# A change to a kernel

A Trainium2 kernel in raw Bass. Each change is traced through the code before it is run; then its result is given, and at the end why.

## The inputs

From the reference program:

~~~python
kernel_name = 'mk_decoder_postln_d1_seqx_r8_2a3434'
~~~

The reference program's inputs, by name, type and shape:

~~~text
x: float32 [4, 256, 256]
ctx_2048: float32 [4, 512, 256]
mask_BxS2_bk0: bool [4, 512]
L0_attn_Wq: float32 [2048, 256]
L0_attn_Wk: float32 [2048, 256]
L0_attn_Wv: float32 [2048, 256]
L0_attn_Wg: float32 [2048, 256]
L0_attn_Wo: float32 [256, 2048]
L0_attn_Ws1: float32 [16, 256]
L0_attn_Ws2: float32 [1024, 16]
L0_attn_bs2: float32 [1024]
L0_attn_g_norm_weight: float32 [128]
L0_ffn_router_weight: float32 [256]
L0_ffn_router_bias: float32 [1]
L0_ffn_w1: float32 [256, 1024]
L0_ffn_b1: float32 [1024]
L0_ffn_w2: float32 [1024, 256]
L0_ffn_b2: float32 [256]
~~~

## The kernel

This version passes the check below. Parts that the changes do not touch are left out, as marked.

~~~python
import numpy as np
import concourse.bass as bass
from concourse import mybir
from contextlib import ExitStack
F32 = mybir.dt.float32
F32R = mybir.dt.float32r
U8 = mybir.dt.uint8
I32 = mybir.dt.int32
ALU = mybir.AluOpType
ACT = mybir.ActivationFunctionType
AX = mybir.AxisListType.X
B, T, D = 4, 256, 256
H, DK, M, R = 16, 128, 64, 16
S2 = 512
DFF = 1024
P = 128
KT = D // P
TT = T // P
PAIRS = H // 2
UNITS = PAIRS * B
# ... lines 21 to 24 left out
NEG = -1e30
C_COS, C_SIN, C_TRI, C_ID, C_ONES, C_ONECOL, C_HALF, C_END = 0, 256, 512, 640, 768, 896, 897, 905
V_GN, V_B1, V_RW, V_RB, V_B2, V_END = 0, 1, 9, 265, 266, 522
W_QK, W_S, W_END = 1024, KT * 1024, KT * 1024 + 128
def decoder_layer(nc, x_tok, x_feat, w_pairs, wo_pairs, ws1, consts, vectors, ctx_feat, ctx_tok,
                  mask, w1, w2, out):
    ctx = ExitStack()
    with ctx:
        def sb(name, shape, dt=F32):
            return ctx.enter_context(nc.sbuf_tensor(name, shape, dt))
        def sem(name):
            return ctx.enter_context(nc.semaphore(name))
        con = sb("con", [P, C_END])
        vec = sb("vec", [P, V_END])
# ... lines 39 to 42 left out
        ones = con[:, C_ONES:C_ONES + P]
# ... lines 44 to 46 left out
        s1 = sb("s1", [P, B * T], F32R)
# ... lines 48 to 89 left out
        mrow = sb("mrow", [1, B, S2 // 4], I32)
        mneg = sb("mneg", [1, B, S2], F32R)
        mval = sb("mval", [1, B])
        valid = sb("valid", [P, B])
        one_r = sb("one_r", [1, P], F32R)
        w1raw = sb("w1raw", [P, KT, DFF])
        w1h, w1l = wh, wl
        w2s = sb("w2s", [P, FT, D])
        halfrb = sb("halfrb", [P, 1])
        bn1, bn2, bn3 = (sb(n, [P, TT, 6]) for n in ("bn1", "bn2", "bn3"))
        st1, st2, st3 = (sb(n, [P, 5, TT]) for n in ("st1", "st2", "st3"))
        mean1, var1, root1 = (sb(n, [P, B, TT]) for n in ("mean1", "var1", "root1"))
# ... lines 102 to 115 left out
        hT = w1raw[:, :, :].rearrange("p k (f t) -> p (k f) t", t=T)
        yb = sb("yb", [P, TT, D])
        res = sb("res", [P, B, TT, D])
        ps = ctx.enter_context(nc.psum_tensor("ps", [P, 8, 512], F32))
        ps_q, ps_k, ps_c = ps[:, 0, :], ps[:, 1, :], ps[:, 1, 0:256]
        ps_vg, ps_o, ps_wo = ps[:, 2:4, :], ps[:, 2, :], ps[:, 3, :]
        ps_aw = ps[:, 4:6, 0:384]
        ps_s, ps_p, ps_qet = ps[:, 4, 0:256], ps[:, 6, 0:256], ps[:, 6, 0:256]
# ... lines 124 to 130 stand in the diff
        ws1_hi, ws1_ok, s1_mm, s1_full, s1_ok = (sem(n) for n in ("ws1_hi", "ws1_ok", "s1_mm", "s1_full", "s1_ok"))
        s1_cp = sem("s1_cp")
        pe_q, pe_k, pe_s, pe_vg, pe_est, pe_c, pe_a, pe_p, pe_qet, pe_w2, pe_o, pe_ogt, pe_wo = (
            sem("pe_" + n) for n in ("q", "k", "s", "vg", "est", "c", "a", "p", "qet", "w2", "o", "ogt", "wo"))
        ac_swq, ac_swk, ac_at, ac_ogh, ac_es, ac_exp, ac_val, ac_qet, ac_th, ac_est, ac_wt, ac_sq = (
            sem("ac_" + n) for n in ("swq", "swk", "at", "ogh", "es", "exp", "val", "qet", "th", "est", "wt", "sq"))
        ve_ss, ve_zs, ve_ze, ve_at, ve_og, ve_qcos, ve_kcos, ve_ok, ve_mx, ve_sc, ve_ogl, ve_qsin = (
            sem("ve_" + n) for n in ("ss", "zs", "ze", "at", "og", "qcos", "kcos", "ok", "mx", "sc", "ogl", "qsin"))
        ve_sum, ve_gate, ve_enz, ve_wt, ve_acc = (sem("ve_" + n) for n in ("sum", "gate", "enz", "wt", "acc"))
        po_rstd, po_okm, po_qe, po_ksin, po_qr, po_kr = (
# ... lines 141 to 148 stand in the diff
        t_pT, t_pTs = sem("t_pT"), (sem("t_pTs0"), sem("t_pTs1"))
        t_pinv, t_pval, t_r, t_x2p, t_bn2, t_st2, t_mean2, t_var2, t_root2, t_x2 = (
            sem("t_" + n) for n in ("pinv", "pval", "r", "x2p", "bn2", "st2", "mean2", "var2", "root2", "x2"))
        t_x2T, t_x2h, t_x2l, t_rprod, t_rz, t_rt, t_rw = (sem("t_" + n) for n in ("x2T", "x2h", "x2l", "rprod", "rz", "rt", "rw"))
        t_h, t_gelu = sem("t_h"), sem("t_gelu")
        t_y, t_yb, t_x3, t_bn3, t_st3, t_mean3, t_var3, t_root3, t_out = (
            sem("t_" + n) for n in ("y", "yb", "x3", "bn3", "st3", "mean3", "var3", "root3", "out"))
# ... lines 156 to 160 left out
        S1_CHUNKS = ((6, slice(0, T)), (6, slice(T, 2 * T)), (7, slice(2 * T, 4 * T)))
# ... lines 162 to 173 left out
        def is_last(u):
            return isinstance(u, int) and u == UNITS - 1
        def is_first(u):
            return isinstance(u, int) and u == 0
        def has_next_pair(p):
            return not (isinstance(p, int) and p == PAIRS - 1)
        with nc.Block() as block:
            @block.sync
            def _(sp):
                by_tile = w_pairs[0][:, 0:W_S].rearrange("p (k c) -> p k c", k=KT)
                sp.dma_start(xraw[:, :, 0:T], x_feat[:, :, 0:T]).then_inc(ld_xf, 16)
                sp.dma_start(raw_tiles[:, :, 0:512], by_tile[:, :, 0:512]).then_inc(ld_w, 16)
# ... lines 186 to 191 stand in the diff
                sp.dma_start(woraw[:, :, :], wo_pairs[0]).then_inc(ld_wo, 16)
                sp.dma_start(acc[:, :, :], x_tok).then_inc(ld_xt, 16)
                sp.wait_ge(x_ok, 2)
# ... lines 195 to 201 stand in the diff
                    sp.wait_ge(w_qk, i)
                    sp.wait_ge(w_vg, i)
                    sp.wait_ge(w_s, i)
                    sp.dma_start(wraw[:, :], w_pairs[bass.ds(i, 1)].rearrange("a p c -> (a p) c")).then_inc(ld_w, 16)
                    sp.wait_ge(w_wo, i)
                    sp.dma_start(woraw[:, :, :], wo_pairs[bass.ds(i, 1)].rearrange("a p h d -> (a p) h d")).then_inc(ld_wo, 16)
                for b in range(B):
                    sp.wait_ge(t_out, b + 1)
                    sp.dma_start(out[:, b, :, :], res[:, b, :, :]).then_inc(stored, 16)
                sp.wait_ge(stored, 16 * B)
            @block.tensor
            def _(pe):
# ... lines 214 to 218 left out
                def project_qk(n, p, b):
# ... lines 220 to 223 left out
                    cols = slice(b * T, (b + 1) * T)
                    for m in range(4):
                        if m == 2:
                            after(pe, ve_kcos, n)
                            after(pe, ac_swk, n)
                            after(pe, ve_enz, n)
                        o = (ps_q if m < 2 else ps_k)[:, (m % 2) * T:(m % 2 + 1) * T]
                        f = slice(m * P, (m + 1) * P)
# ... lines 232 to 234 left out
                    mm.then_inc(pe_k, 1)
# ... lines 236 to 322 left out
                def project_out(u, p, b):
# ... lines 324 to 327 left out
                    if not is_last(u):
                        if isinstance(u, int) and u == UNITS - 2:
# ... lines 330 to 341 left out
                def slot_inner(c):
                    bank, t = S1_CHUNKS[c]
                    passes(ps[:, bank, 0:t.stop - t.start], [(ws1h[:, k, :], ws1l[:, k, :], xh[:, k, t], xl[:, k, t]) for k in range(KT)]).then_inc(s1_mm, 1)
                pe.wait_ge(x_ok, 1)
# ... lines 346 to 365 stand in the diff
                        pe.wait_ge(ve_qcos, UNITS)
                    else:
                        pe.wait_ge(t_prob, TT * b)
                    for tt in range(TT):
                        for k in range(KT):
                            mm = pe.transpose(ps[:, 0, (tt * KT + k) * P:(tt * KT + k + 1) * P], acc[:, b * TT + tt, k * P:(k + 1) * P], ident)
                    mm.then_inc(t_x1T, 1)
# ... lines 373 to 384 stand in the diff
                    for k in range(KT):
                        mm = pe.matmul(o, x1T[:, tt, k, :], ctxf[:, b, k, :], start=False, stop=(k == KT - 1))
                    mm.then_inc(t_sc, 1)
                def turn_memory(b):
                    pe.wait_ge(t_prob, TT * b + TT)
                    if b == 0:
                        pe.wait_ge(ve_acc, UNITS - 1)
                        pe.wait_ge(ve_wt, 2 * UNITS)
                    elif b == 1:
                        pe.wait_ge(ve_acc, UNITS)
                    for tt in range(TT):
                        for m in range(MT):
                            mm = pe.transpose(ps[:, 3 + tt, m * P:(m + 1) * P], prob[:, tt, m * P:(m + 1) * P], ident)
                    mm.then_inc(t_pT, 1)
                def readout(b):
                    for tt in range(TT):
# ... lines 401 to 403 left out
                        for m in range(MT):
                            mm = pe.matmul(ps[:, 5, tt * D:(tt + 1) * D], probT[:, tt, m, :], ctxt[:, b, m, :], start=(m == 0), stop=(m == MT - 1))
                    mm.then_inc(t_r, 1)
                def turn_x2(b):
                    pe.wait_ge(t_x2, b + 1)
                    for k in range(KT):
                        for tt in range(TT):
                            mm = pe.transpose(ps[:, 6, (k * TT + tt) * P:(k * TT + tt + 1) * P], acc[:, b * TT + tt, k * P:(k + 1) * P], ident)
                    mm.then_inc(t_x2T, 1)
# ... lines 413 to 419 stand in the diff
                        after(pe, t_gelu, FT * b + f - 2 if f > 2 else FT * b)
                        c = slice(f * P, (f + 1) * P)
                        passes(ps[:, H_BANK[f % 3], 0:T], [(w1h[:, k, c], w1l[:, k, c], x2h[:, k, :, :].rearrange("p a t -> p (a t)"),
                               x2l[:, k, :, :].rearrange("p a t -> p (a t)")) for k in range(KT)]).then_inc(t_h, 1)
                def down(b):
# ... lines 425 to 427 left out
                    else:
                        pe.wait_ge(t_prob, TT * B)
                    for tt in range(TT):
                        for f in range(FT):
                            mm = pe.matmul(ps[:, Y_BANK[b], tt * D:(tt + 1) * D], hT[:, f, tt * P:(tt + 1) * P], w2s[:, f, :], start=(f == 0), stop=(f == FT - 1))
                    mm.then_inc(t_y, 1)
                def step(u, p, b):
                    nb = (b + 1) % B
# ... lines 436 to 442 stand in the diff
                    slot_scores(u)
                    if not is_first(u):
                        turn_outputs(u - 1)
# ... lines 446 to 451 stand in the diff
                    if is_last(u):
                        memory_scores(0, 1)
                    else:
                        slot_sums(u + 1)
                    token_weights(u, b)
                    if not is_first(u):
# ... lines 458 to 463 left out
                turn_outputs(UNITS - 1)
                memory_scores(1, 0)
                memory_scores(1, 1)
                project_out(UNITS - 1, PAIRS - 1, B - 1)
# ... lines 468 to 485 left out
            def _(act):
                def copy(o, i):
                    return act.activation(o, i, ACT.Copy)
                def swap(n, src, dst, done, ready, used):
# ... lines 490 to 492 left out
                    copy(dst[64:128, :], src[0:64, :]).then_inc(done, 1)
# ... lines 494 to 497 left out
                def values(n, b):
                    act.wait_ge(pe_vg, n + 1)
                    after(act, pe_o, n - 1)
                    copy(val[:, b % 2, :, :], ps_vg[:, :, 0:256]).then_inc(ac_val, 1)
# ... lines 502 to 505 left out
                def slots_turned(n, b):
                    act.wait_ge(pe_est, n + 1)
                    after(act, pe_w2, n - 1)
                    copy(esT[:, b % 2, :], ps_est).then_inc(ac_est, 1)
                def off_diagonal(u, dst, ready, used, done):
                    after(act, used, u)
                    for h in range(2):
                        act.wait_ge(ready, 2 * u + h + 1)
                        copy(dst[:, h, P:T], ps_aw[:, h, P:T]).then_inc(done, 1)
# ... lines 515 to 518 left out
                def outputs_turned(u):
                    act.wait_ge(pe_ogt, u + 1)
                    after(act, pe_wo, u)
                    copy(ogh[:, :, :], ps_ogt.rearrange("p (a d) -> p a d", a=4)).then_inc(ac_ogh, 1)
                def split_qk(p):
                    act.wait_ge(ld_w, 16 * p + 16)
                    after(act, pe_k, 4 * p)
                    copy(wh[:, :, 0:512], raw_tiles[:, :, 0:512]).then_inc(w_hi, 1)
                def split_vg(p):
                    after(act, pe_vg, 4 * p)
                    copy(wh[:, :, 512:1024], raw_tiles[:, :, 512:1024]).then_inc(wv_hi, 1)
                    after(act, pe_s, 4 * p)
                    copy(ws2[:, :], wraw[:, W_S:W_END]).then_inc(ws_hi, 1)
                def split_wo(p):
                    act.wait_ge(ld_wo, 16 * p + 16)
                    after(act, pe_wo, 4 * p)
                    act.activation(woh[:, :, :], woraw[:, :, :], ACT.Copy, scale=gn[:, 0:1]).then_inc(wo_hi, 1)
                def inner_full(c):
                    bank, t = S1_CHUNKS[c]
                    act.wait_ge(s1_mm, c + 1)
                    act.activation(s1_raw[:, t], ps[:, bank, 0:t.stop - t.start], ACT.Identity,
# ... lines 540 to 542 left out
                copy(ws1h, ws1_raw).then_inc(ws1_hi, 1)
                act.wait_ge(ld_wv0, 32)
                split_vg(0)
                act.wait_ge(ld_xr, 16)
                copy(xh[:, :, T:B * T], xraw[:, :, T:B * T]).then_inc(x_hi, 1)
                swap(0, ps_q, swq, ac_swq, pe_q, ve_qsin)
                act.wait_ge(ld_con, 16)
                inner_full(0)
                act.wait_ge(s1_full, 1)
                copy(s1[:, 0:T], s1_raw[:, 0:T]).then_inc(s1_cp, 1)
                swap(0, ps_k, swk, ac_swk, ve_kcos, po_ksin)
                values(0, 0)
                tanh_gate(0)
                exp_slots(0)
                slots_turned(0, 0)
                inner_full(1)
# ... lines 559 to 566 stand in the diff
                    act.activation(prob[:, tt, :], ps[:, SCORE_BANK[tt], :], ACT.Exp, bias=nmax[:, b, tt:tt + 1],
                                   scale=float(D) ** -0.5, accum_out=psums[:, b, tt:tt + 1]).then_inc(t_prob, 1)
                def memory_turned(b):
                    act.wait_ge(t_pT, b + 1)
                    after(act, t_r, b)
                    copy(probT[:, 0, :, :], ps[:, 3, :].rearrange("p (m t) -> p m t", m=MT)).then_inc(t_pTs[0], 1)
                def x2_turned(b):
                    act.wait_ge(t_x2T, b + 1)
                    after(act, t_h, FT * b)
                    copy(x2h, ps[:, 6, :].rearrange("p (k a t) -> p k a t", k=KT, a=TT)).then_inc(t_x2h, 1)
                def gelu(b):
                    act.wait_ge(t_rz, b + 1)
                    act.activation(rt[:, b, :], rz[:, b, :], ACT.Tanh, bias=halfrb[:, 0:1], scale=0.5).then_inc(t_rt, 1)
                    for f in range(FT):
# ... lines 581 to 583 left out
                        act.activation(hT[:, f, :], ps[:, H_BANK[f % 3], 0:T], ACT.Gelu_apprx_tanh,
                                       bias=vec[:, V_B1 + f:V_B1 + f + 1]).then_inc(t_gelu, 1)
                def step(u, p, b):
                    nb = (b + 1) % B
                    if not is_first(u):
# ... lines 589 to 593 left out
                    if not is_first(u):
# ... lines 595 to 605 left out
                    copy(qeT[:, :], ps_qet).then_inc(ac_qet, 1)
# ... lines 607 to 611 left out
                    if b == 2 and has_next_pair(p):
                        split_qk(p + 1)
                    off_diagonal(u, wt, pe_w2, pe_o, ac_wt)
                    if is_last(u):
# ... lines 616 to 634 stand in the diff
                x2_turned(1)
                gelu(1)
                exp_memory(2, 0)
                exp_memory(2, 1)
# ... lines 639 to 647 left out
            def _(ve):
# ... lines 649 to 657 left out
                def times_cos(n, src, dst, ready, used, done):
                    ve.wait_ge(ready, n + 1)
                    after(ve, used, n)
                    ve.tensor_tensor(heads(dst[:, :]), heads(src), cos2, ALU.mult).then_inc(done, 1)
                def q_times_sin(n):
                    ve.wait_ge(ac_swq, n + 1)
                    after(ve, po_qr, n)
                    ve.tensor_tensor(heads(qsin[:, :]), heads(swq[:, :]), sin2, ALU.mult).then_inc(ve_qsin, 1)
                def causal(u, dst, ready, used, done):
                    after(ve, used, u)
                    for h in range(2):
                        ve.wait_ge(ready, 2 * u + h + 1)
                        ve.tensor_tensor(diag(dst[:, h, :]), diag(ps_aw[:, h, :]), tri2, ALU.mult).then_inc(done, 1)
# ... lines 671 to 674 left out
                def gates(n, b):
                    ve.wait_ge(ac_th, n + 1)
                    ve.scalar_tensor_tensor(out=gate[:, b % 2, :, :], in0=th[:, :, :], scalar=1.0,
                                            in1=ps_vg[:, :, 256:512], op0=ALU.add, op1=ALU.mult).then_inc(ve_gate, 1)
                def inverse_sums(n):
                    ve.wait_ge(pe_c, n + 1)
                    after(ve, po_qe, n)
                    ve.reciprocal(enz[:, :], ps_c).then_inc(ve_enz, 1)
                def mean_square(u):
                    ve.wait_ge(ac_sq, u + 1)
                    after(ve, ve_ze, u)
                    ve.tensor_reduce(ss[:, :], sq[:, :, :], AX, ALU.add).then_inc(ve_ss, 1)
                    ve.wait_ge(ve_sum, u + 1)
                    ve.scalar_tensor_tensor(out=zs[:, :], in0=sume[:, :], scalar=EPS, in1=sume[:, :],
                                            op0=ALU.mult, op1=ALU.mult).then_inc(ve_zs, 1)
# ... lines 690 to 692 left out
                    ve.scalar_tensor_tensor(out=ze[:, :], in0=ss[:, :], scalar=1.0 / DK, in1=zs[:, :],
                                            op0=ALU.mult, op1=ALU.add).then_inc(ve_ze, 1)
                def gated(u, b):
# ... lines 696 to 698 left out
                    for g in range(4):
                        mm = ve.scalar_tensor_tensor(
                            out=og[:, g, :], in0=ps_o[:, g * P:(g + 1) * P], scalar=rstd[:, g:g + 1],
                            in1=gate[:, b % 2, g // 2, (g % 2) * DK:(g % 2 + 1) * DK], op0=ALU.mult, op1=ALU.mult)
                    mm.then_inc(ve_og, 1)
                def low_outputs(u):
                    ve.wait_ge(ac_ogh, u + 1)
                    after(ve, pe_wo, u)
                    ve.tensor_tensor(ogl[:, :, :], ps_ogt.rearrange("p (a d) -> p a d", a=4), ogh[:, :, :].bitcast(F32), ALU.subtract).then_inc(ve_ogl, 1)
                def accumulate(u, b):
# ... lines 709 to 711 left out
                    ve.tensor_tensor(a, ps_wo.rearrange("p (a d) -> p a d", a=TT), a, ALU.add).then_inc(ve_acc, 1)
                def low_qk(p):
                    ve.wait_ge(w_hi, p + 1)
                    ve.tensor_tensor(wl[:, :, 0:512], raw_tiles[:, :, 0:512],
                                     wh[:, :, 0:512].bitcast(F32), ALU.subtract).then_inc(w_qk, 1)
                def low_ws2(p):
                    ve.wait_ge(ws_hi, p + 1)
                    ve.tensor_tensor(ws2[64:128, :], wraw[64:128, W_S:W_END], ws2[64:128, :].bitcast(F32), ALU.subtract).then_inc(w_s, 1)
                def low_wo(p):
                    ve.wait_ge(wo_hi, p + 1)
                    ve.scalar_tensor_tensor(out=wol[:, :, :], in0=woraw[:, :, :], scalar=gn[:, 0:1], in1=woh[:, :, :].bitcast(F32),
                                            op0=ALU.mult, op1=ALU.subtract).then_inc(w_wo, 1)
                def low_inner(t, n):
                    ve.wait_ge(s1_cp, n)
                    for q in (32, 96):
                        ins = ve.tensor_tensor(s1[q:q + 32, t], s1_raw[q:q + 32, t], s1[q:q + 32, t].bitcast(F32), ALU.subtract)
                    ins.then_inc(s1_ok, 1)
                def low_x(t):
                    ve.tensor_tensor(xl[:, :, t], xraw[:, :, t], xh[:, :, t].bitcast(F32), ALU.subtract).then_inc(x_ok, 1)
                ve.wait_ge(ld_xf, 16)
                ve.tensor_copy(xh[:, :, 0:T], xraw[:, :, 0:T]).then_inc(x0_hi, 1)
                ve.wait_ge(x0_hi, 1)
                low_x(slice(0, T))
                low_qk(0)
# ... lines 736 to 757 stand in the diff
                    ins.then_inc(s_bn, 1)
                    ve.wait_ge(s_bn, b + 1)
                    ve.tensor_tensor(st[:, 0, :], bn[:, :, 1], bn[:, :, 4], ALU.add)
                    ve.tensor_tensor(st[:, 1, :], bn[:, :, 1], bn[:, :, 4], ALU.subtract)
                    ve.tensor_tensor(st[:, 2, :], bn[:, :, 2], bn[:, :, 5], ALU.add).then_inc(s_st, 1)
                    ve.wait_ge(s_st, b + 1)
                    ve.tensor_scalar(mean[:, b, :], st[:, 0, :], 0.5, None, ALU.mult)
                    ve.scalar_tensor_tensor(out=st[:, 3, :], in0=st[:, 1, :], scalar=0.25, in1=st[:, 1, :], op0=ALU.mult, op1=ALU.mult)
                    ve.tensor_scalar(st[:, 4, :], st[:, 2, :], 1.0 / D, eps, ALU.mult, ALU.add).then_inc(s_mean, 1)
                    ve.wait_ge(s_mean, b + 1)
                    ve.tensor_tensor(var[:, b, :], st[:, 3, :], st[:, 4, :], ALU.add).then_inc(s_var, 1)
                def normalise(b, dst, mean, root, s_root, s_out):
                    ve.wait_ge(s_root, b + 1)
                    for tt in range(TT):
                        ins = ve.tensor_scalar(dst(tt), acc[:, b * TT + tt, :], mean[:, b, tt:tt + 1], root[:, b, tt:tt + 1], ALU.subtract, ALU.mult)
                    ins.then_inc(s_out, 1)
                def in_place(b):
                    return lambda tt: acc[:, b * TT + tt, :]
                def moments_x1(b):
                    ve.wait_ge(ve_acc, UNITS - B + b + 1)
# ... lines 778 to 790 stand in the diff
                    ve.tensor_copy(x1T[:, :, :, :], ps[:, 0, :].rearrange("p (a k t) -> p a k t", a=TT, k=KT)).then_inc(t_x1Ts, 1)
                def max_memory(b, tt):
                    ve.wait_ge(t_sc, TT * b + tt + 1)
                    ve.tensor_reduce(smax[:, b, tt:tt + 1], ps[:, SCORE_BANK[tt], :], AX, ALU.max).then_inc(t_max, 1)
                    ve.wait_ge(t_max, TT * b + tt + 1)
                    ve.tensor_scalar(nmax[:, b, tt:tt + 1], smax[:, b, tt:tt + 1], -float(D) ** -0.5, None, ALU.mult).then_inc(t_nmax, 1)
                def memory_turned(b):
                    ve.wait_ge(t_pT, b + 1)
                    after(ve, t_r, b)
                    ve.tensor_copy(probT[:, 1, :, :], ps[:, 4, :].rearrange("p (m t) -> p m t", m=MT)).then_inc(t_pTs[1], 1)
                    ve.wait_ge(t_prob, TT * b + TT)
                    ve.reciprocal(pinv[:, b, :], psums[:, b, :]).then_inc(t_pinv, 1)
                    ve.wait_ge(t_pinv, b + 1)
                    ve.tensor_scalar(pval[:, b, :], pinv[:, b, :], valid[:, b:b + 1], None, ALU.mult).then_inc(t_pval, 1)
                def add_memory(b):
                    ve.wait_ge(t_r, b + 1)
                    ve.wait_ge(t_pval, b + 1)
                    for tt in range(TT):
                        ins = ve.scalar_tensor_tensor(out=acc[:, b * TT + tt, :], in0=ps[:, 5, tt * D:(tt + 1) * D], scalar=pval[:, b, tt:tt + 1],
                                                      in1=acc[:, b * TT + tt, :], op0=ALU.mult, op1=ALU.add)
# ... lines 811 to 815 left out
                def router(b):
                    ve.wait_ge(t_x2, b + 1)
                    ve.tensor_tensor(rprod[:, :, :], acc[:, b * TT:(b + 1) * TT, :], vec[:, V_RW:V_RW + D].unsqueeze(1).broadcast_to([P, TT, D]), ALU.mult).then_inc(t_rprod, 1)
                    ve.wait_ge(t_rprod, b + 1)
                    ve.tensor_reduce(rz[:, b, :], rprod[:, :, :], AX, ALU.add).then_inc(t_rz, 1)
                def low_x2(b):
                    ve.wait_ge(t_x2h, b + 1)
                    after(ve, t_h, FT * b)
                    ve.tensor_tensor(x2l, ps[:, 6, :].rearrange("p (k a t) -> p k a t", k=KT, a=TT), x2h.bitcast(F32),
                                     ALU.subtract).then_inc(t_x2l, 1)
                def add_ffn(b):
                    ve.wait_ge(t_rt, b + 1)
                    ve.tensor_scalar(rw[:, b, :], rt[:, b, :], 0.25, 0.25, ALU.mult, ALU.add).then_inc(t_rw, 1)
                    ve.wait_ge(t_y, b + 1)
                    b2 = vec[:, V_B2:V_B2 + D].unsqueeze(1).broadcast_to([P, TT, D])
                    ve.tensor_tensor(yb[:, :, :], ps[:, Y_BANK[b], :].rearrange("p (a d) -> p a d", a=TT), b2, ALU.add).then_inc(t_yb, 1)
                    ve.wait_ge(t_yb, b + 1)
                    ve.wait_ge(t_rw, b + 1)
                    for tt in range(TT):
                        ins = ve.scalar_tensor_tensor(out=acc[:, b * TT + tt, :], in0=yb[:, tt, :], scalar=rw[:, b, tt:tt + 1], in1=acc[:, b * TT + tt, :],
                                                      op0=ALU.mult, op1=ALU.add)
# ... lines 837 to 839 left out
                def norm_out(b):
                    normalise(b, lambda tt: res[:, b, tt, :], mean3, root3, t_root3, t_out)
                def step(u, p, b):
                    nb = (b + 1) % B
# ... lines 844 to 855 stand in the diff
                    ve.wait_ge(pe_p, u + 1)
                    ve.wait_ge(ve_enz, u + 1)
                    after(ve, po_okm, u)
                    ve.tensor_tensor(ok[:, :], ps_p, enz[:, :], ALU.mult).then_inc(ve_ok, 1)
                    ve.wait_ge(ve_ok, u + 1)
                    ve.tensor_reduce(mx[:, :], groups(ok[:, :]), AX, ALU.max).then_inc(ve_mx, 1)
                    if not is_last(u):
                        clip(u + 1)
                    if not is_first(u):
                        low_outputs(u - 1)
                    if not is_last(u):
                        q_times_sin(u + 1)
# ... lines 868 to 873 stand in the diff
                        gates(u + 1, nb)
                    causal(u, wt, ac_wt, pe_o, ve_wt)
                    if not is_last(u):
                        inverse_sums(u + 1)
                    else:
                        max_memory(0, 1)
                    if b == 2 and has_next_pair(p):
                        low_qk(p + 1)
# ... lines 882 to 899 stand in the diff
                add_memory(0)
                low_outputs(UNITS - 1)
                max_memory(1, 0)
                norm_x2(0)
# ... lines 904 to 906 left out
                accumulate(UNITS - 1, B - 1)
                moments_x1(3)
                norm_x1(2)
                norm_x1(3)
# ... lines 911 to 931 left out
            def _(po):
                sin2 = sin.unsqueeze(1).broadcast_to([P, 2, T])
                def rotate(n):
                    po.wait_ge(ac_swk, n + 1)
                    after(po, po_kr, n)
                    po.tensor_tensor(ksin[:, :].rearrange("p (h t) -> p h t", h=2), swk[:, :].rearrange("p (h t) -> p h t", h=2), sin2, ALU.mult).then_inc(po_ksin, 1)
                    po.wait_ge(ve_qcos, n + 1)
                    po.wait_ge(ve_qsin, n + 1)
                    after(po, pe_a, n)
                    po.tensor_tensor(qr[:, :], qcos[:, :], qsin[:, :], ALU.add).then_inc(po_qr, 1)
                    po.wait_ge(ve_kcos, n + 1)
                    po.wait_ge(po_ksin, n + 1)
                    po.tensor_tensor(kr[:, :], kcos[:, :], ksin[:, :], ALU.add).then_inc(po_kr, 1)
                def inverse_root(u):
                    po.wait_ge(ve_ze, u + 1)
                    after(po, ve_og, u)
                    po.tensor_tensor(rstd[:, :], ze[:, :], con[:, C_HALF:C_HALF + 4], ALU.pow).then_inc(po_rstd, 1)
                def low_vg(p):
                    po.wait_ge(wv_hi, p + 1)
                    po.tensor_tensor(wl[:, :, 512:1024], raw_tiles[:, :, 512:1024],
                                     wh[:, :, 512:1024].bitcast(F32), ALU.subtract).then_inc(w_vg, 1)
                low_vg(0)
                po.wait_ge(ld_con, 16)
                rotate(0)
# ... lines 956 to 961 stand in the diff
                                     mx[:, :].unsqueeze(2).broadcast_to([P, 4, M]), ALU.subtract).then_inc(po_okm, 1)
                    po.wait_ge(ac_exp, u + 1)
                    after(po, pe_qet, u)
                    po.tensor_tensor(qe[:, :, :], ee[:, :].rearrange("p (a m) -> p a m", a=TT),
                                     enz[:, :].rearrange("p (a m) -> p a m", a=TT), ALU.mult).then_inc(po_qe, 1)
                    if not is_last(u):
# ... lines 968 to 983 stand in the diff
                    root(b, var3, root3, t_var3, t_root3)
                    root(b + 1, var2, root2, t_var2, t_root2)
                root(3, var2, root2, t_var2, t_root2)
                root(2, var3, root3, t_var3, t_root3)
                root(3, var3, root3, t_var3, t_root3)
def _constants():
# ... lines 990 to 994 left out
    con[:, C_TRI:C_TRI + P] = np.triu(np.ones((P, P)))
# ... lines 996 to 1045 left out
~~~

## The check

Each version is built for the chip and then run in the instruction-level simulator with its race detector on. The run must end, and the outputs must be finite and agree with the reference within bounds. A version can fail by a data race, a semaphore race, a deadlock, NaN or inf, wrong values, a read of memory that it has not written, or a refusal by the build. The simulator fills memory that was never written with NaN and refuses most reads of bytes that still belong to an earlier tile.

## Change 1, to the kernel above

~~~diff
--- before.py
+++ after.py
@@ -124,7 +124,7 @@
         ps_ogt, ps_est = ps[:, 7, :], ps[:, 7, 0:256]
         ld_con, ld_vec, ld_xf, ld_xt, ld_ws1 = (sem("ld_" + n) for n in ("con", "vec", "xf", "xt", "ws1"))
         ld_w, ld_wo = sem("ld_w"), sem("ld_wo")
-        ld_wv0, ld_xr = sem("ld_wv0"), sem("ld_xr")
+        ld_wv0, ld_xr, ld_mask = sem("ld_wv0"), sem("ld_xr"), sem("ld_mask")
         w_hi, w_qk, w_vg, w_s = sem("w_hi"), sem("w_qk"), sem("w_vg"), sem("w_s")
         wv_hi, ws_hi, wo_hi, w_wo = sem("wv_hi"), sem("ws_hi"), sem("wo_hi"), sem("w_wo")
         gn_ok, x0_hi, x_hi, x_ok = sem("gn_ok"), sem("x0_hi"), sem("x_hi"), sem("x_ok")
@@ -141,8 +141,8 @@
             sem("po_" + n) for n in ("rstd", "okm", "qe", "ksin", "qr", "kr"))
         ld_tail = sem("ld_tail")
         stored = sem("stored")
-        w1_hi, w1_ok, mask_ok, mval_ok, pe_valid, valid_ok, one_ok, rb_ok = (
-            sem(n) for n in ("w1_hi", "w1_ok", "mask_ok", "mval_ok", "pe_valid", "valid_ok", "one_ok", "rb_ok"))
+        w1_hi, w1_ok, mask_ok, mval_ok, pe_valid, valid_ok = (
+            sem(n) for n in ("w1_hi", "w1_ok", "mask_ok", "mval_ok", "pe_valid", "valid_ok"))
         t_bn1, t_st1, t_mean1, t_var1, t_root1, t_x1, t_x1T, t_x1Ts = (
             sem("t_" + n) for n in ("bn1", "st1", "mean1", "var1", "root1", "x1", "x1T", "x1Ts"))
         t_sc, t_max, t_nmax, t_prob = (sem("t_" + n) for n in ("sc", "max", "nmax", "prob"))
@@ -186,6 +186,7 @@
                 sp.dma_start(ws1_raw, ws1).then_inc(ld_ws1, 16)
                 sp.dma_start(raw_tiles[:, :, 512:1024], by_tile[:, :, 512:1024]).then_inc(ld_wv0, 16)
                 sp.dma_start(wraw[:, W_S:W_END], w_pairs[0][:, W_S:W_END]).then_inc(ld_wv0, 16)
+                sp.dma_start(mrow[:, :, :], mask).then_inc(ld_mask, 16)
                 sp.dma_start(con[:, :], consts).then_inc(ld_con, 16)
                 sp.dma_start(xraw[:, :, T:B * T], x_feat[:, :, T:B * T]).then_inc(ld_xr, 16)
                 sp.dma_start(vec[:, :], vectors).then_inc(ld_vec, 16)
@@ -195,7 +196,6 @@
                 sp.wait_ge(s1_ok, 2)
                 sp.dma_start(ctxf[:, :, :, :], ctx_feat).then_inc(ld_tail, 16)
                 sp.dma_start(ctxt[:, :, :, :], ctx_tok).then_inc(ld_tail, 16)
-                sp.dma_start(mrow[:, :, :], mask).then_inc(ld_tail, 16)
                 sp.dma_start(w1raw[:, :, :], w1).then_inc(ld_tail, 16)
                 sp.dma_start(w2s[:, :, :], w2).then_inc(ld_tail, 16)
                 with sp.Fori(1, PAIRS) as i:
@@ -346,20 +346,19 @@
                 project_qk(0, 0, 0)
                 pe.wait_ge(ws1_ok, 1)
                 slot_inner(0)
+                pe.wait_ge(ld_con, 16)
+                pe.wait_ge(mval_ok, 1)
+                pe.matmul(ps[:, 7, 0:B], ones[0:1, :], mval[:, :], start=True, stop=True).then_inc(pe_valid, 1)
                 project_vg(0, 0, 0)
                 pe.wait_ge(s1_ok, 1)
                 slots(0, 0, 0)
-                pe.wait_ge(ld_con, 16)
+                pe.wait_ge(valid_ok, 1)
                 slot_sums(0)
                 pe.wait_ge(x_ok, 2)
                 pe.wait_ge(s1_full, 1)
                 slot_inner(1)
                 pe.wait_ge(ac_est, 1)
                 slot_inner(2)
-                def any_token():
-                    pe.wait_ge(mval_ok, 1)
-                    pe.wait_ge(ve_enz, UNITS)
-                    pe.matmul(ps[:, 1, 0:B], ones[0:1, :], mval[:, :], start=True, stop=True).then_inc(pe_valid, 1)
                 def turn_x1(b):
                     pe.wait_ge(t_x1, b + 1)
                     if b == 0:
@@ -373,12 +372,9 @@
                 def memory_scores(b, tt):
                     pe.wait_ge(t_x1Ts, b + 1)
                     if b == 0 and tt == 0:
-                        pe.wait_ge(valid_ok, 1)
+                        pe.wait_ge(ve_enz, UNITS)
                         pe.wait_ge(mask_ok, 1)
-                        pe.wait_ge(one_ok, 1)
                     if b > 0:
-                        pe.wait_ge(t_prob, TT * b)
-                    if b == 3:
                         pe.wait_ge(t_prob, TT * b)
                     o = ps[:, SCORE_BANK[tt], :]
                     pe.matmul(o, one_r[:, :], mneg[:, b, :], start=True, stop=False)
@@ -413,7 +409,7 @@
                 def hidden(b):
                     pe.wait_ge(t_x2l, b + 1)
                     if b == 0:
-                        pe.wait_ge(w1_ok, 1)
+                        pe.wait_ge(w1_ok, 2)
                         pe.wait_ge(ve_og, UNITS)
                         pe.wait_ge(ve_ogl, UNITS)
                     for f in range(FT):
@@ -436,7 +432,6 @@
                     np_ = p + 1 if b == B - 1 and has_next_pair(p) else p
                     scores(u)
                     if is_last(u):
-                        any_token()
                         turn_x1(0)
                     else:
                         project_qk(u + 1, np_, nb)
@@ -446,6 +441,8 @@
                     if is_last(u):
                         memory_scores(0, 0)
                     else:
+                        if is_first(u):
+                            pe.wait_ge(s1_ok, 2)
                         slots(u + 1, np_, nb)
                         project_vg(u + 1, np_, nb)
                     turn_probs(u)
@@ -559,8 +556,6 @@
                 inner_full(2)
                 act.wait_ge(s1_full, 3)
                 copy(s1[:, T:B * T], s1_raw[:, T:B * T]).then_inc(s1_cp, 1)
-                act.wait_ge(gn_ok, 1)
-                split_wo(0)
                 def exp_memory(b, tt):
                     act.wait_ge(t_nmax, TT * b + tt + 1)
                     after(act, t_pT, b)
@@ -616,19 +611,22 @@
                         exp_memory(0, 1)
                     if b == 2 and has_next_pair(p):
                         split_vg(p + 1)
-                    if b == 0 and not is_first(u):
+                    if b == 0:
+                        if is_first(u):
+                            act.wait_ge(gn_ok, 1)
                         split_wo(p)
                     if b == 2 and not has_next_pair(p):
-                        act.wait_ge(ld_tail, 80)
+                        act.wait_ge(ld_tail, 64)
+                        act.wait_ge(pe_k, UNITS)
+                        copy(w1h[:, :, 0:512], w1raw[:, :, 0:512]).then_inc(w1_hi, 1)
                         act.wait_ge(pe_vg, UNITS)
-                        copy(w1h[:, :, :], w1raw[:, :, :]).then_inc(w1_hi, 1)
+                        copy(w1h[:, :, 512:1024], w1raw[:, :, 512:1024]).then_inc(w1_hi, 1)
                 over_main(act, step)
                 square(UNITS - 1)
                 memory_turned(0)
                 outputs_turned(UNITS - 1)
                 exp_memory(1, 0)
                 exp_memory(1, 1)
-                act.wait_ge(rb_ok, 1)
                 x2_turned(0)
                 gelu(0)
                 memory_turned(1)
@@ -736,22 +734,28 @@
                 ve.wait_ge(ws1_hi, 1)
                 ve.tensor_tensor(ws1l, ws1_raw, ws1h.bitcast(F32), ALU.subtract).then_inc(ws1_ok, 1)
                 low_ws2(0)
+                m8 = mrow[:, :, :].bitcast(U8)
+                ve.wait_ge(ld_mask, 16)
+                ve.tensor_reduce(mval[:, :], m8, AX, ALU.max).then_inc(mval_ok, 1)
+                ve.tensor_scalar(mneg[:, :, :], m8, -NEG, NEG, ALU.mult, ALU.add)
                 ve.wait_ge(ld_con, 16)
+                ve.tensor_copy(one_r[:, :], ones[0:1, :]).then_inc(mask_ok, 1)
                 times_cos(0, ps_q, qcos, ac_swq, po_qr, ve_qcos)
                 times_cos(0, ps_k, kcos, pe_k, po_kr, ve_kcos)
                 low_inner(slice(0, T), 1)
                 q_times_sin(0)
+                ve.wait_ge(pe_valid, 1)
+                ve.tensor_copy(valid[:, :], ps[:, 7, 0:B]).then_inc(valid_ok, 1)
                 clip(0)
                 ve.wait_ge(x_hi, 1)
                 low_x(slice(T, B * T))
                 gates(0, 0)
                 inverse_sums(0)
-                low_inner(slice(T, B * T), 2)
                 ve.wait_ge(ld_vec, 16)
+                ve.tensor_scalar(halfrb[:, :], vec[:, V_RB:V_RB + 1], 0.5, None, ALU.mult)
                 ve.tensor_scalar(gn[:, :], vec[:, V_GN:V_GN + 1], 0.5, None, ALU.mult).then_inc(gn_ok, 1)
+                ve.wait_ge(ld_xt, 16)
                 ve.wait_ge(gn_ok, 1)
-                low_wo(0)
-                ve.wait_ge(ld_xt, 16)
                 def moments(b, eps, bn, st, mean, var, s_bn, s_st, s_mean, s_var):
                     for tt in range(TT):
                         ins = ve.bn_stats(bn[:, tt, :], acc[:, b * TT + tt, :])
@@ -778,13 +782,6 @@
                     moments(b, EPS, bn1, st1, mean1, var1, t_bn1, t_st1, t_mean1, t_var1)
                 def norm_x1(b):
                     normalise(b, in_place(b), mean1, root1, t_root1, t_x1)
-                def small_inputs():
-                    ve.tensor_scalar(halfrb[:, :], vec[:, V_RB:V_RB + 1], 0.5, None, ALU.mult).then_inc(rb_ok, 1)
-                    ve.wait_ge(ld_tail, 80)
-                    m8 = mrow[:, :, :].bitcast(U8)
-                    ve.tensor_scalar(mneg[:, :, :], m8, -NEG, NEG, ALU.mult, ALU.add).then_inc(mask_ok, 1)
-                    ve.tensor_reduce(mval[:, :], m8, AX, ALU.max).then_inc(mval_ok, 1)
-                    ve.tensor_copy(one_r[:, :], ones[0:1, :]).then_inc(one_ok, 1)
                 def x1_turned(b):
                     ve.wait_ge(t_x1T, b + 1)
                     after(ve, t_sc, TT * b)
@@ -844,12 +841,14 @@
                     if not is_first(u):
                         mean_square(u - 1)
                     causal(u, at, ac_at, pe_p, ve_at)
+                    if is_first(u):
+                        low_inner(slice(T, B * T), 2)
                     if is_last(u):
-                        ve.wait_ge(pe_valid, 1)
-                        ve.tensor_copy(valid[:, :], ps[:, 1, 0:B]).then_inc(valid_ok, 1)
                         x1_turned(0)
                     if not is_first(u):
                         gated(u - 1, (b - 1) % B)
+                    if b >= 2 and not has_next_pair(p):
+                        moments_x1(b - 2)
                     if not is_last(u):
                         times_cos(u + 1, ps_q, qcos, ac_swq, po_qr, ve_qcos)
                         times_cos(u + 1, ps_k, kcos, pe_k, po_kr, ve_kcos)
@@ -868,6 +867,8 @@
                     ve.wait_ge(ac_exp, u + 1)
                     after(ve, ve_zs, u)
                     ve.tensor_reduce(sume[:, :], groups(ee[:, :]), AX, ALU.add).then_inc(ve_sum, 1)
+                    if b >= 2 and not has_next_pair(p):
+                        norm_x1(b - 2)
                     if is_last(u):
                         max_memory(0, 0)
                     else:
@@ -882,18 +883,11 @@
                         low_ws2(p + 1)
                     if not is_first(u):
                         accumulate(u - 1, (b - 1) % B)
-                    if b == 0 and not is_first(u):
+                    if b == 0:
                         low_wo(p)
-                    if not has_next_pair(p):
-                        moments_x1(b - 1)
-                        if b == 1:
-                            small_inputs()
-                        if b == 2:
-                            norm_x1(0)
                 over_main(ve, step)
                 mean_square(UNITS - 1)
-                ve.wait_ge(valid_ok, 1)
-                norm_x1(1)
+                moments_x1(2)
                 gated(UNITS - 1, B - 1)
                 memory_turned(0)
                 x1_turned(1)
@@ -956,6 +950,8 @@
                 def step(u, p, b):
                     if not is_first(u):
                         inverse_root(u - 1)
+                    if b >= 2 and not has_next_pair(p):
+                        root(b - 2, var1, root1, t_var1, t_root1)
                     po.wait_ge(ve_mx, u + 1)
                     after(po, ac_exp, u)
                     po.tensor_tensor(okm[:, :].rearrange("p (g m) -> p g m", g=4), ok[:, :].rearrange("p (g m) -> p g m", g=4),
@@ -968,16 +964,18 @@
                         rotate(u + 1)
                     if b == 2 and has_next_pair(p):
                         low_vg(p + 1)
-                    if not has_next_pair(p):
-                        root(b - 1, var1, root1, t_var1, t_root1)
-                    if b == 2 and not has_next_pair(p):
-                        po.wait_ge(w1_hi, 1)
-                        po.tensor_tensor(w1l[:, :, :], w1raw[:, :, :], w1h[:, :, :].bitcast(F32), ALU.subtract).then_inc(w1_ok, 1)
+                    if b >= 2 and not has_next_pair(p):
+                        low_w1(b - 2)
+                def low_w1(half):
+                    c = slice(half * 512, (half + 1) * 512)
+                    po.wait_ge(w1_hi, half + 1)
+                    po.tensor_tensor(w1l[:, :, c], w1raw[:, :, c], w1h[:, :, c].bitcast(F32), ALU.subtract).then_inc(w1_ok, 1)
                 def root(b, var, out_root, ready, done):
                     po.wait_ge(ready, b + 1)
                     po.tensor_tensor(out_root[:, b, :], var[:, b, :], con[:, C_HALF:C_HALF + TT], ALU.pow).then_inc(done, 1)
                 over_main(po, step)
                 inverse_root(UNITS - 1)
+                root(2, var1, root1, t_var1, t_root1)
                 root(0, var2, root2, t_var2, t_root2)
                 root(3, var1, root1, t_var1, t_root1)
                 for b in range(2):
~~~

### Trace

1. Hunks in order.
   - `ld_mask` is added; `one_ok` and `rb_ok` go.
   - SP: the `mrow` load moves into the first group on `ld_mask`. `ld_tail` keeps four DMAs.
   - PE start: a `ones` by `mval` matmul into `ps[:, 7, 0:B]`, with waits on `ld_con`, `mval_ok` and later `valid_ok`. `any_token` (bank 1) goes.
   - PE `memory_scores`: `ve_enz` replaces `valid_ok` and `one_ok`; the repeated `b == 3` wait goes. `hidden` waits `w1_ok` 2.
   - PE step: `s1_ok` 2 before `slots` in unit 0.
   - ACT: `split_wo(0)` moves into step 0; `w1h` is copied in two halves; `ld_tail` 64.
   - VE start: `mval`, `mneg`, `one_r`, `valid`, `halfrb` are written here. `low_inner(.., 2)` and `low_wo(0)` move into step 0.
   - VE tail: `moments_x1` and `norm_x1` move to `b - 2`, and `moments_x1(2)` follows the loop.
   - Pool: `root(b - 2)` stands earlier in the step, `low_w1` works by halves, `root(2, ...)` follows the loop.

2. Mask load. `mrow`, `mneg`, `mval`, `valid`, `one_r` and `halfrb` each have their own `sb(...)`, so an early write lands on no other tensor. One DMA raises `ld_mask` to 16, and VE waits 16. The Trainium skill's DMA page says only the full count means the data landed. Both readers of `m8` follow that wait on VE.

3. Does the new PE matmul form a cycle? PE has issued `project_qk(0)` and `slot_inner(0)`, then waits `mval_ok`. VE reaches the reduce after `low_x`, `low_qk(0)`, `ws1l` and `low_ws2(0)`. The last needs `ws_hi` from `split_vg(0)`, whose `after(act, pe_vg, 0)` asks no PE work. VE then runs `times_cos` (needs `pe_q`, `pe_k`, both earlier) and `low_inner(.., 1)` (needs `s1_cp` 1, from `s1_mm` 1, also earlier). It reaches `pe.valid`'s wait, `ve.wait_ge(pe_valid, 1)`, before `clip(0)`. PE issued the matmul before `slots(0)`, so neither side waits on the other's later work.

4. Bank 7. PE writes columns 0:4, and VE reads after `pe_valid`. The next bank 7 writer should be the turned slots, `ps_est`. They depend on `exp_slots`, which follows `clip(0)`. The body of `slot_sums` is left out, but `pe.wait_ge(valid_ok, 1)` stands before it, and it cannot transpose exponentials not yet made. `project_vg` writes banks 2 and 3. `slot_inner(2)` waits `ac_est`. The operands are F32 with K=1, M=128, N=4, all initialised: `ones` by `ld_con`, `mval` by `mval_ok`.

5. `mask_ok` now covers `mneg` and `one_r`: it sits on the `one_r` copy, issued after `mneg` on VE. The vector queue is strict FIFO. `one_r` reads `ones` after `ld_con` 16. `halfrb` precedes `gn`, whose increment is `gn_ok`. ACT waits `gn_ok` 1 in step 0, long before `gelu(0)`. Both removed waits are replaced.

6. The VE wait on `valid_ok` is gone, yet `memory_turned(0)` reads `valid` as a scalar. The skill's vector page warns that a same-engine read after write needs a semaphore. PE waits `valid_ok` before `slot_sums(0)`, and VE waits `pe_c` 1 in `inverse_sums(0)`. That supplies the order transitively.

7. `low_inner(.., 2)` moved past `causal(0, at, ...)`. Who reads `s1[:, T:]` first? `slots(1)` in PE step 0, now behind `s1_ok` 2. VE reaches it after `ac_at` 2, which needs only `scores(0)`; `s1_cp` 2 comes from ACT's prologue. No cycle. Bank 6 holds `slot_inner(1)`, and `slot_scores(0)` later overwrites it as `ps_p`. The product consuming `at` follows `ve_at`; `causal` waits `ac_at`, and ACT passed `s1_full` 3 before issuing step 0. The old order is retained through ACT.
   SP still waits `s1_ok` 2 and `x_ok` 2 before the tail loads. The declaration of `s1_raw` is left out, so no alias can be judged; on VE only the `at` write is newly ahead of this read.

8. `low_wo(0)` and `split_wo(0)`. ACT in step 0 waits `gn_ok` and `ld_wo` 16, then raises `wo_hi` to 1; VE ends step 0 with `low_wo(0)`, raising `w_wo` to 1. The first `project_out` has unit 0 as argument behind `not is_first(u)`, hence step 1. SP waits `w_wo` 1 before reloading `woraw`. For p=3 both sides run once at b=0, giving 4.

9. With `ld_tail` no longer behind `mask_ok`, who orders `ctxf` before `memory_scores(0, 0)`? ACT waits `ld_tail` 64 (four DMAs by 16) at unit UNITS-2=30. VE in unit 31 runs `causal(31, at, ...)`, waiting `ac_at` 64 from ACT's step 31. Only after that does `x1_turned(0)` raise `t_x1Ts` to 1, which PE awaits. The load is therefore ordered transitively, as are `ctxt` and `w2s`.

10. Score banks: `ve_enz` 32 formerly stood in `any_token`. It now stands in `memory_scores(0, 0)`, before the score write. VE produces count 32 in unit 30. `turn_x1(0)` uses bank 0 behind `ve_qcos` 32, which follows `ac_swq`.

11. Split w1. `w1h, w1l = wh, wl`. Columns 0:512 are the q/k weights (`m` 0..3 by 128); the last reader is `project_qk(31)` in PE unit 30, covered by `pe_k` 32. Columns 512:1024 wait `pe_vg` 32. Pool writes `wl` halves after `w1_hi` 1 and 2, inheriting those orders. `low_w1(0)` runs at b=2 after `rotate(31)`, so it withholds no Pool result that unit 30 needs; `low_w1(1)` runs at b=3. `w1_ok` reaches 2 and `hidden(0)` waits 2. `hT` overlays `w1raw`, but gelu writes it only after `t_h`, after both subtractions.

12. Moments. Unit 30, b=2: `moments_x1(0)` waits `ve_acc` 32-4+0+1=29. `accumulate(28)` ran in unit 29, giving 29. Unit 31: `moments_x1(1)` waits 30, met in unit 30. After the loop `moments_x1(2)` waits 31, met in unit 31. `moments_x1(3)` follows `accumulate(31)`, 32.
    Pool `root(0)` at unit 30 follows `inverse_root(29)`, which `gated(29)` needs before VE reaches the moments; `norm_x1(0)` then waits `t_root1` 1. Roots run 0, 1, 2, 3 and the norms 0, 1, then 2, 3, so every threshold matches. Both `root` and `low_w1` are defined before `over_main(po, step)` runs.

13. Could the old `moments_x1(b - 1)` have met b=-1, disturbing the counts? `over_main` is left out. The old last-pair code had no guard for b=0, which suggests that step carries a symbolic p; the new `b >= 2` guard runs exactly twice either way. All last-pair counts in step 12 hold.

14. `turn_x1(0)` at unit 31 waits `t_x1` 1, raised in unit 30, so VE's later wait on `t_x1T` cannot close a cycle. Each changed semaphore is raised by one engine only, and none is cleared.

15. Weighing: no fault follows from the printed lines. The riskiest new access is PE's read of `ctxf` without its own load wait; `ve.wait_ge(ready, 2 * u + h + 1)` with `ac_at` ahead of `x1_turned(0)` closes it. What remains is in omitted alias declarations and helper bodies. The forecast is a pass.

Verdict before the run: it passes the check (chance of passing: 85 in 100).

### Result

The version passed the check.

## Why change 1 passed

A near version failed with a data race:

~~~text
RaceCondition: Single-core race (core 0)
READ(s1) without proper synchronization with prior op WRITE(s1) which is DVE instruction #18, but this READ is only synchronized with DVE instructions through #17.
Prior Instruction I-2144 : DVE TensorTensor wait:S[s1_cp]>=2 out=[dt.float32r@s1_set+33024:[[1024, 32], [1, 768]]] in=[dt.float32@ctxt_set+131328:[[4096, 32], [1, 768]], dt.float32@s1_set+33024:[[1024, 32], [1, 768]]] op=AluOpType.subtract 
[cut]
~~~

From that version to this one (the hunks that bear on the fault; 20 others are left out):

~~~diff
--- before.py
+++ after.py
@@ -447,4 +442,6 @@
                         memory_scores(0, 0)
                     else:
+                        if is_first(u):
+                            pe.wait_ge(s1_ok, 2)
                         slots(u + 1, np_, nb)
                         project_vg(u + 1, np_, nb)
~~~

The place most likely to break is the move of `low_inner(slice(T, B * T), 2)` from the VE prologue into unit 0, after `causal(0, at, ...)`. It writes the low parts of `s1` for columns 256 to 1023. `slots(1)` in PE unit 0 is likely the first reader of that range. In the earlier kernel the write preceded `causal`, so a PE wait on later VE work such as `ve_at` likely covered it. After the move that wait stops one instruction short.

The near version already has the move but lacks `pe.wait_ge(s1_ok, 2)` under `is_first(u)`. Its message names a DVE subtract waiting `s1_cp>=2`. Offset 33024 is 32 × 1024 + 256, so it is the `q = 32` piece from column T. It is instruction #18, with the reader ordered only through #17, likely the second `causal` multiply. The printed part of the message does not name the reader.

The added wait orders `slots(1)` behind the increment carried by the later `q = 96` piece, and so behind both. No cycle follows: VE needs `ac_at` 2 and `s1_cp` 2, neither of which needs `slots(1)`. The deciding rule comes from the message: a read must be ordered after the write, as here through the increment of the later `q = 96` piece, and being ordered after an earlier instruction of the same engine does not suffice.

On a chip. No chip run of this version is shown, and a pass in the simulator leaves that open.

The trace in hindsight. Step 7 decided it, naming `slots(1)` and `s1_ok` 2. Its words "on VE only the `at` write is newly ahead of this read" are false: the `halfrb` and `gn` writes, and the new `mval`, `mneg`, `one_r` and `valid` writes, also precede it now.

Step 15 ranks the `ctxf` read as riskiest, while the near failure lay in `s1`.

Steps 4, 6, 7, 8 and 13 lean on left-out bodies: `slot_sums`, `slot_scores`, `project_out` and `over_main`. The pass settles for the simulator their doubts about bank 7, `valid` and the last-pair counts. The message also shows `s1_raw` being read at a `ctxt_set` address, the alias step 7 left open; `sp.wait_ge(s1_ok, 2)` before the `ctxt` load covers it.

To carry over. When a producer moves later on its engine, past an increment that consumers already wait on, check that each first reader waits on a semaphore raised by the moved write or by something after it. Check also that the new wait closes no cycle.
